# A change to a kernel

A Trainium2 kernel in raw Bass. Each change is traced through the code before it is run; then its result is given, and at the end why.

## The inputs

From the reference program:

~~~python
kernel_name = 'mk_flamingo_gated_d2_seqx_r8_46c3a9'
~~~

The reference program's inputs, by name, type and shape:

~~~text
x: float32 [16, 128, 256]
ctx_2048: float32 [16, 128, 256]
mask_Bx1x2048_fk1: float32 [16, 1, 256]
g_xattn: float32 [2]
g_ffn: float32 [2]
L0_xattn_Wq: float32 [128, 128]
L0_xattn_bq: float32 [128]
L0_xattn_Wk: float32 [128, 128]
L0_xattn_bk: float32 [128]
L0_xattn_Wv: float32 [128, 128]
L0_xattn_bv: float32 [128]
L0_ffn_gate_w: float32 [1024, 256]
L0_ffn_gate_b: float32 [1024]
L0_ffn_val_w: float32 [1024, 256]
L0_ffn_val_b: float32 [1024]
L0_ffn_out_w: float32 [256, 1024]
L0_ffn_out_b: float32 [256]
L1_xattn_q_w: float32 [256, 2048]
L1_xattn_q_b: float32 [2048]
L1_xattn_k_w: float32 [256, 2048]
L1_xattn_k_b: float32 [2048]
L1_xattn_v_w: float32 [256, 2048]
L1_xattn_v_b: float32 [2048]
L1_xattn_ki_w: float32 [256, 2048]
L1_xattn_ki_b: float32 [2048]
L1_xattn_vi_w: float32 [256, 2048]
L1_xattn_vi_b: float32 [2048]
L1_xattn_o_w: float32 [2048, 256]
L1_xattn_o_b: float32 [256]
L1_xattn_nq_s: float32 [2048]
L1_xattn_nkt_s: float32 [2048]
L1_xattn_nki_s: float32 [2048]
L1_ffn_positions: int32 [2, 128]
L1_ffn_ln1_w: float32 [256]
L1_ffn_ln2_w: float32 [256]
L1_ffn_q_w: float32 [3072, 256]
L1_ffn_kv_w: float32 [4160, 256]
L1_ffn_o_w: float32 [256, 2048]
L1_ffn_gate_w: float32 [16, 256]
L1_ffn_w1: float32 [16, 352, 256]
L1_ffn_w2: float32 [16, 256, 176]
L1_ffn_sh_gu_w: float32 [704, 256]
L1_ffn_sh_down_w: float32 [256, 352]
~~~

## The kernel

This version passes the check below. Parts that the changes do not touch are left out, as marked.

~~~python
import numpy as np
from contextlib import ExitStack
import concourse.bass as bass
from concourse import mybir
from concourse.bass import ds
F32 = mybir.dt.float32
F32R = mybir.dt.float32r
BF16 = mybir.dt.bfloat16
ALU = mybir.AluOpType
ACT = mybir.ActivationFunctionType
AX = mybir.AxisListType
P = 128
BATCHES, TOKENS, DIM = 16, 128, 256
# ... lines 14 to 20 left out
ROUND = 12582912.0
class Scope:
# ... lines 23 to 29 left out
    def sb(self, name, shape, dt=F32):
        return self.stack.enter_context(self.nc.sbuf_tensor(f"{self.tag}_{name}", shape, dt))
    def ps(self, name, shape, dt=F32):
        return self.stack.enter_context(self.nc.psum_tensor(f"{self.tag}_{name}", shape, dt))
    def sem(self, name):
        self.sems.append(self.nc.alloc_semaphore(f"{self.tag}_{name}"))
        return self.sems[-1]
def after(eng, sem, value):
    if not (isinstance(value, int) and value <= 0):
        eng.wait_ge(sem, value)
# ... lines 40 to 50 left out
def make_resident(nc, stack, io):
    x = stack.enter_context(nc.sbuf_tensor("x_sb", [P, BATCHES, DIM], F32))
    ident = stack.enter_context(nc.sbuf_tensor("ident", [P, P], F32))
# ... lines 54 to 64 left out
def attend_channels(nc, res, io, gate):
    x_sb, ident = res["x"], res["ident"]
    with ExitStack() as stack:
# ... lines 68 to 89 left out
        xn = s.sb("xn", [P, 2, DIM])
# ... lines 91 to 110 left out
        add = s.sb("add", [P, DIM])
# ... lines 112 to 136 left out
        rden_ready, x_done = s.sem("rden_ready"), s.sem("x_done")
        heads = nc.dram_tensor("a_heads", (2, 2, P, DIM), F32, kind="Internal").ap()
        U = A_HEADS
        ALL = BATCHES * U
        FIRST = 4
        SLOTS = range(-U, ALL + 4 * U)
# ... lines 143 to 189 left out
        with nc.Block() as block:
            @block.sync
            def _(sp):
                lo, rest = slice(0, FIRST), slice(FIRST, BATCHES)
                sp.dma_start(x_sb[:, lo, :], io["x"][lo].rearrange("b p n -> p b n")).then_inc(ld_x[0], 16)
# ... lines 195 to 198 left out
                sp.dma_start(x_sb[:, rest, :], io["x"][rest].rearrange("b p n -> p b n")).then_inc(ld_x[1], 16)
                sp.dma_start(g[:, :], gate.broadcast_to([P, 1])).then_inc(ld_g, 16)
# ... lines 201 to 234 left out
            def _(pool):
# ... lines 236 to 241 left out
                def centre(b):
# ... lines 243 to 246 left out
                    pool.tensor_tensor(xm[:, b % 2, :], xn[:, b % 2, :], tm[:, b, :], ALU.mult).then_inc(xm_ready, 1)
# ... lines 248 to 262 left out
                def close(b):
# ... lines 264 to 266 left out
                    pool.tensor_tensor(add[:, :], num[:, b % 2, :], rden[:, :], ALU.mult).then_inc(x_done, 1)
                    pool.wait_ge(x_done, 3 * b + 1)
                    pool.tensor_tensor(add[:, :], add[:, :], tgm[:, b % 2, :], ALU.mult).then_inc(x_done, 1)
                    pool.wait_ge(x_done, 3 * b + 2)
                    pool.tensor_tensor(x_sb[:, b, :], x_sb[:, b, :], add[:, :], ALU.add).then_inc(x_done, 1)
# ... lines 272 to 289 left out
            def _(act):
                lo, rest = slice(0, FIRST), slice(FIRST, BATCHES)
                act.dma_start(tm[:, lo, :].rearrange("p b n -> p (b n)"),
                              io["mask"][:, 0:FIRST * DIM].broadcast_to([P, FIRST * DIM])).then_inc(ld_m[0], 16)
# ... lines 294 to 302 left out
                act.activation(wh[:, :], wraw[:, :], ACT.Copy).then_inc(w_hi, 1)
                act.wait_ge(ld_b, 32)
                act.activation(bhi[:, :], braw[:, :], ACT.Copy).then_inc(b_hi, 1)
                act.wait_ge(ld_e, 16)
                act.activation(mhi[:, :], mraw[:, :], ACT.Copy).then_inc(m_hi, 1)
                def normal_x(b):
                    act.wait_ge(nbias_ready, 2 if b >= FIRST else 1)
                    after(act, xm_ready, b - 1)
                    act.activation(xn[:, b % 2, :], x_sb[:, b, :], ACT.Identity, scale=rstd[:, b:b + 1],
                                   bias=nbias[:, b:b + 1]).then_inc(xn_ready, 1)
# ... lines 313 to 317 left out
                def round_piece(b, kind, part):
# ... lines 319 to 324 left out
                    act.activation(hi[:, part, :, :], proj[bank_of(b, kind, part)][:, :, :], ACT.Copy).then_inc(hi_s, 1)
                def read_v(b):
# ... lines 327 to 329 left out
                    act.activation(vT[:, b % A_BUFS, :, :, 0:A_HD],
                                   proj[bank_of(b, "v", 0)][:, :, 0:P].rearrange("p t (h d) -> p t h d", h=A_HEADS),
                                   ACT.Copy).then_inc(v_ready, 1)
                def read_maxima(b):
# ... lines 334 to 337 left out
                    act.activation(mT[:, b % 2, :], s1[use % S1_BANKS][0:A_HEADS, 0, :], ACT.Copy, scale=-1.0)\
                        .then_inc(mT_ready, 1)
                def gated_mask(b):
                    act.wait_ge(ld_m[b >= FIRST], 16)
                    after(act, x_done, 3 * (b - 2) + 2)
                    act.activation(tgm[:, b % 2, :], tm[:, b, :], ACT.Copy, scale=tg[:, 0:1]).then_inc(tgm_ready, 1)
                def exponential(w):
# ... lines 345 to 349 left out
                    act.activation(prob[:, w % PR, :, :], s2[w % 2][:, :, :], ACT.Exp, scale=1.0 / A_ROOT)\
                        .then_inc(prob_ready, 1)
                def copy_out(b, half):
# ... lines 353 to 355 left out
                    act.activation(osb[:, b % 2, 2 * half:2 * half + 2, :], out[:, :, :], ACT.Copy)\
                        .then_inc(out_copied, 1)
                for t in SLOTS:
# ... lines 359 to 374 left out
            def _(pe):
# ... lines 376 to 454 left out
                for t in SLOTS:
# ... lines 456 to 473 left out
            def _(dve):
                def statistics(a, b, base):
                    for n in range(a, b):
                        dve.bn_stats(stats[:, n, :], x_sb[:, n, :]).then_inc(ln_own, 1)
# ... lines 478 to 490 left out
                dve.tensor_tensor(wl[:, :], wraw[:, :], wh[:, :].bitcast(F32), ALU.subtract).then_inc(w_lo, 1)
# ... lines 492 to 512 left out
                def take_max(b, u):
# ... lines 514 to 517 left out
                    dve.tensor_reduce(mx[:, b % 2, :, h], s1[s1_use(b, u) % S1_BANKS][:, :, :], AX.X, ALU.max)\
                        .then_inc(max_ready, 1)
                def invert(b, k):
                    c = slice(P * k, P * k + P)
                    dve.wait_ge(moved[b % 2], 32 * (b // 2 + 1))
                    after(dve, x_done, 3 * (b - 1) + 1)
                    dve.reciprocal(rden[:, c], den[:, b % 2, c]).then_inc(rden_ready, 1)
                for t in SLOTS:
# ... lines 526 to 534 left out
                dve.wait_ge(x_done, 3 * BATCHES)
def bit_linear_ffn(nc, res, gate_w, val_w, out_w, bias, bias_part, out_b, gate, blank_rows):
    x_sb, ident = res["x"], res["ident"]
    HID = 4 * DIM
# ... lines 539 to 544 stand in the diff
        tmp = s.sb("tmp", [P, 3, KT * HID])
        junk = s.sb("junk", [P, KT * HID])
        back = s.sb("back", [P, 1])
        wq = s.sb("wq", [P, 3, KT * HID], BF16)
        braw = s.sb("braw", [3, 2, HID])
        bpart = s.sb("bpart", [3, 1])
        bcoef = s.sb("bcoef", [3, 2])
        bneg = s.sb("bneg", [3, 2, HID], F32R)
        brow = s.sb("brow", [P, 2, HID], F32R)
# ... lines 554 to 564 left out
        gwt = s.sb("gwt", [P, 1])
# ... lines 566 to 570 left out
        xn = s.sb("xn", [P, BATCHES, DIM])
        gx = s.sb("gx", [P, BATCHES])
        rx = s.sb("rx", [P, BATCHES])
        sx = s.sb("sx", [P, BATCHES])
        sc = s.sb("sc", [P, 2, BATCHES])
        sparts = [s.sb(f"sparts{k}", [P, 2, n]) for k, n in enumerate((FIRST, BATCHES - FIRST))]
        sT = [s.sb(f"sT{k}", [2 * n, P]) for k, n in enumerate((FIRST, BATCHES - FIRST))]
        sraw = s.sb("sraw", [3, BATCHES * P])
        srow = s.sb("srow", [P, BATCHES * P], F32R)
        xr = s.sb("xr", [P, 2, DIM])
# ... lines 581 to 596 stand in the diff
        consts_ready, tanh_ready, obt_ready, warm_done = (s.sem(n) for n in ("consts", "tanh", "obt_r", "warm_d"))
        rows_blank = s.sem("rows_blank")
        ln_own, var_ready, rstd_ready, xn_ready = (s.sem(n) for n in ("ln_own", "var_r", "rstd_r", "xn_r"))
        gx_own, sx_ready, s_hi, s_lo = (s.sem(n) for n in ("gx_own", "sx_r", "s_hi", "s_lo"))
        sT_psum, sT_ready, srow_ready = (s.sem(n) for n in ("sT_psum", "sT_r", "srow_r"))
        wabs_ready, w_psum, w_own, rgw_ready = (s.sem(n) for n in ("wabs_r", "w_psum", "w_own", "rgw_r"))
        rounded, clipped, weights_ready = (s.sem(n) for n in ("rounded", "clipped", "weights_r"))
        coef_ready = s.sem("coef_r")
        bneg_ready, brow_ready, sc_ready, gwt_ready = (s.sem(n) for n in ("bneg_r", "brow_r", "sc_r", "gwt_r"))
        xr_ready, xq_ready, xT_psum, xT_ready = (s.sem(n) for n in ("xr_r", "xq_r", "xT_psum", "xT_r"))
        g_psum, v_psum, silu_ready, h_ready = (s.sem(n) for n in ("g_psum", "v_psum", "silu_r", "h_r"))
# ... lines 608 to 614 stand in the diff
        def part_of(n):
            return 1 if n < FIRST else 2
        with nc.Block() as block:
            @block.sync
            def _(sp):
                for k, w in enumerate((gate_w, val_w, out_w)):
                    sp.dma_start(raw[:, k, :], w).then_inc(ld_w[k], 16)
                sp.dma_start(braw[:, :, :].rearrange("p w n -> p (w n)"), bias).then_inc(ld_b, 16)
                sp.dma_start(bpart[:, :], bias_part).then_inc(ld_b, 16)
                sp.dma_start(g[:, :], gate.broadcast_to([P, 1])).then_inc(ld_b, 16)
                sp.dma_start(obb[:, :], out_b.broadcast_to([P, DIM])).then_inc(ld_b, 16)
                for k, (a, b) in enumerate(PARTS):
                    sp.wait_ge(sT_ready, k + 1)
# ... lines 628 to 633 stand in the diff
                pool.memset(ones[:, :], 1.0).then_inc(consts_ready, 1)
                pool.memset(back[:, :], ROUND).then_inc(consts_ready, 1)
                pool.tensor_copy(identb[:, :], ident[:, :]).then_inc(consts_ready, 1)
                pool.wait_ge(consts_ready, 4)
                for k, (a, b) in enumerate(PARTS):
                    pool.wait_ge(var_ready, k + 1)
                    pool.tensor_tensor(rstd[:, a:b], var[:, a:b], half[:, a:b], ALU.pow).then_inc(rstd_ready, 1)
                    if k == 0:
# ... lines 642 to 650 stand in the diff
                    act.wait_ge(ld_w[k], 16)
                    after(act, wabs_ready, k)
                    act.activation(junk[:, :], raw[:, k, :], ACT.Abs, accum_out=wabs[:, k:k + 1]).then_inc(wabs_ready, 1)
                def split_scale(k):
                    a, b = PARTS[k]
                    act.wait_ge(sx_ready, k + 1)
                    act.activation(sparts[k][:, 0, :].bitcast(F32R), sx[:, a:b], ACT.Copy).then_inc(s_hi, 1)
                def scale_rows(k):
                    a, b = PARTS[k]
                    act.wait_ge(ld_s, 48 * (k + 1))
                    act.wait_ge(rows_blank, 2)
                    act.activation(srow[0:3, P * a:P * b], sraw[:, P * a:P * b], ACT.Copy).then_inc(srow_ready, 1)
# ... lines 663 to 669 stand in the diff
                    act.activation(tmp[:, k, :], raw[:, k, :], ACT.Identity, scale=rgw[:, k:k + 1], bias=back[:, 0:1])\
                        .then_inc(rounded, 1)
                def negated_bias(k):
                    act.wait_ge(coef_ready, k + 1)
                    act.activation(bneg[:, k, :], braw[:, k, :], ACT.Copy, scale=bcoef[:, k:k + 1]).then_inc(bneg_ready, 1)
                def rounded_x(n):
                    act.wait_ge(sx_ready, part_of(n))
                    act.wait_ge(consts_ready, 4)
                    after(act, xq_ready, n - 1)
                    act.activation(xr[:, n % 2, :], xn[:, n, :], ACT.Identity, scale=sx[:, n:n + 1], bias=back[:, 0:1])\
                        .then_inc(xr_ready, 1)
                def turned_x(n):
                    act.wait_ge(xT_psum, n + 1)
                    after(act, v_psum, 2 * (n - 2))
                    act.activation(xqT[:, n % 3, :, :], xT_ps[:, :, :], ACT.Copy).then_inc(xT_ready, 1)
                def silu(n, c):
                    if c == 0:
                        act.wait_ge(sc_ready, part_of(n))
                    act.wait_ge(g_psum, 2 * n + c + 1)
                    after(act, h_ready, 2 * (n - 1) + c + 1)
                    act.activation(gs[:, HALF * c:HALF * c + HALF], gv[c][:, :], ACT.Silu, scale=sc[:, 0, n:n + 1])\
                        .then_inc(silu_ready, 1)
                def rounded_h(n, c):
# ... lines 693 to 699 stand in the diff
                    after(act, o_psum, n)
                    act.activation(hqT[:, :, :], hT_ps[:, :, :], ACT.Copy).then_inc(hT_ready, 1)
                absolute(0)
                split_scale(0)
                rounded_x(0)
                absolute(1)
                turned_scale(0)
# ... lines 707 to 719 stand in the diff
                scaled_weights(1)
                negated_bias(1)
                scale_rows(0)
                absolute(2)
                act.wait_ge(tanh_ready, 1)
                act.activation(obt[:, :], obb[:, :], ACT.Copy, scale=tg[:, 0:1]).then_inc(obt_ready, 1)
                rounded_x(2)
                turned_x(1)
                act.activation(warm[:, :], back[:, :], ACT.Silu).then_inc(warm_done, 1)
                split_scale(1)
                for n in SLOTS:
                    if known(n + 1):
                        silu(n + 1, 0)
                        silu(n + 1, 1)
                    if n == -1:
# ... lines 735 to 749 stand in the diff
                    pe.wait_ge(consts_ready, 4)
                    pe.wait_ge(wabs_ready, k + 1)
                    after(pe, w_own, 2 * k)
                    pe.matmul(w_ps[:, k:k + 1], ones[:, :], wabs[:, k:k + 1], start=True, stop=True).then_inc(w_psum, 1)
                def turn_scale(k):
                    a, b = PARTS[k]
# ... lines 756 to 762 stand in the diff
                    after(pe, xT_ready, n)
                    for k in range(KT):
                        mm = pe.transpose(xT_ps[:, k, :], xq[:, n % 2, P * k:P * k + P], identb[:, :])
                    mm.then_inc(xT_psum, 1)
                def branch(n, w):
# ... lines 768 to 770 left out
                    for c in range(2):
                        o = gv[2 * w + c]
                        after(pe, (silu_ready, h_ready)[w], 2 * (n - 1) + c + 1)
                        for k in range(KT):
                            col = HID * k + HALF * c
                            pe.matmul(o[:, :], xqT[:, n % 3, k, :], wq[:, w, col:col + HALF],
                                      start=(k == 0), stop=False)
                        if c == 0:
                            pe.wait_ge(srow_ready, part_of(n))
# ... lines 780 to 787 left out
                        mm = pe.transpose(hT_ps[:, k, :], hq[:, P * k:P * k + P], identb[:, :])
                    mm.then_inc(hT_psum, 1)
                def project(n):
                    pe.wait_ge(hT_ready, n + 1)
# ... lines 792 to 800 stand in the diff
                turn_scale(0)
                weight_sum(1)
                for n in SLOTS:
                    if known(n + 1):
# ... lines 805 to 807 left out
                    if known(n + 2):
                        branch(n + 2, 0)
                    if known(n - 1):
                        project(n - 1)
                    if known(n + 3):
# ... lines 813 to 815 left out
                    if known(n):
                        turn_h(n)
            @block.vector
            def _(dve):
                def statistics(a, b):
                    base = 2 * a
                    for n in range(a, b):
                        dve.bn_stats(stats[:, n, :], x_sb[:, n, :]).then_inc(ln_own, 1)
# ... lines 824 to 828 left out
                def normalise(k):
                    a, b = PARTS[k]
                    dve.wait_ge(rstd_ready, k + 1)
                    for n in range(a, b):
                        dve.tensor_scalar(xn[:, n, :], x_sb[:, n, :], mv[:, n, 0:1], rstd[:, n:n + 1],
                                          ALU.subtract, ALU.mult).then_inc(xn_ready, 1)
                    dve.wait_ge(xn_ready, b)
                    dve.tensor_reduce(gx[:, a:b], xn[:, a:b, :], AX.X, ALU.max, apply_absolute_value=True)\
# ... lines 837 to 842 left out
                    dve.tensor_scalar(sx[:, a:b], rx[:, a:b], 127.0, None, ALU.mult).then_inc(sx_ready, 1)
                def scale_rest(k):
                    a, b = PARTS[k]
                    dve.wait_ge(s_hi, k + 1)
                    dve.wait_ge(sx_ready, k + 1)
                    dve.tensor_tensor(sparts[k][:, 1, :], sx[:, a:b], sparts[k][:, 0, :], ALU.subtract).then_inc(s_lo, 1)
                def weight_scale(k):
                    dve.wait_ge(w_psum, k + 1)
                    dve.tensor_scalar(gw[:, k:k + 1], w_ps[:, k:k + 1], 1.0 / (DIM * HID), 1e-5, ALU.mult, ALU.max)\
# ... lines 852 to 855 left out
                def clip_weights(k):
                    dve.wait_ge(rounded, k + 1)
                    dve.tensor_scalar(tmp[:, k, :], tmp[:, k, :], ROUND - 1.0, ROUND + 1.0, ALU.max, ALU.min)\
                        .then_inc(clipped, 1)
                    dve.wait_ge(clipped, k + 1)
                    dve.tensor_scalar(wq[:, k, :], tmp[:, k, :], ROUND, None, ALU.subtract).then_inc(weights_ready, 1)
# ... lines 862 to 865 left out
                def bias_rows(k):
                    dve.wait_ge(bneg_ready, k + 1)
                    dve.wait_ge(rows_blank, 2)
                    dve.scalar_tensor_tensor(brow[0:3, k, :], braw[:, k, :], rgw[0:3, k:k + 1], bneg[:, k, :].bitcast(F32),
                                             ALU.mult, ALU.add).then_inc(brow_ready, 1)
                def token_scales(k):
                    a, b = PARTS[k]
                    dve.wait_ge(w_own, 4)
                    dve.wait_ge(sx_ready, k + 1)
                    dve.tensor_scalar(sc[:, 0, a:b], gx[:, a:b], gw127[:, 0:1], None, ALU.mult)
                    dve.tensor_scalar(sc[:, 1, a:b], gx[:, a:b], gw127[:, 1:2], None, ALU.mult).then_inc(sc_ready, 1)
                def quantise_x(n):
                    dve.wait_ge(xr_ready, n + 1)
                    after(dve, xT_psum, n - 1)
                    dve.tensor_scalar(xq[:, n % 2, :], xr[:, n % 2, :], ROUND, 127.0, ALU.subtract, ALU.min)\
                       .then_inc(xq_ready, 1)
                def hidden(n, c):
# ... lines 883 to 902 stand in the diff
                    after(dve, hT_psum, n)
                    dve.tensor_scalar(hq[:, cols], hr[:, cols], ROUND, 127.0, ALU.subtract, ALU.min).then_inc(hq_ready, 1)
                def add_out(n):
# ... lines 906 to 912 stand in the diff
                normalise(0)
                scale_rest(0)
                weight_scale(0)
                bias_coefficient(0)
# ... lines 917 to 929 left out
                dve.wait_ge(w_own, 6)
                dve.wait_ge(tanh_ready, 1)
                dve.tensor_tensor(gwt[:, :], gw[:, 2:3], tg[:, :], ALU.mult).then_inc(gwt_ready, 1)
                dve.wait_ge(gwt_ready, 1)
# ... lines 934 to 949 stand in the diff
HEADS, HD = 16, 128
INNER = HEADS * HD
GB = 4
# ... lines 953 to 956 left out
def prepare_tokens(nc, x_sb, ident, xn, xTh, xTl, eps, weight=None, centre=False, fetch=None, saved=None):
    with ExitStack() as stack:
# ... lines 959 to 965 left out
        turned = [s.ps(f"turned{k}", [P, KT, 2, P]) for k in range(4)]
# ... lines 967 to 970 left out
        with nc.Block() as block:
            @block.sync
            def _(sp):
                if weight is not None:
                    sp.dma_start(wb[:, :], weight.broadcast_to([P, DIM])).then_inc(ld, 16)
# ... lines 976 to 986 left out
            def _(pe):
                for m in range(PAIRS):
                    pe.wait_ge(xn_ready, 2 * m + 2)
                    after(pe, lo_ready, m - 3)
                    for b in range(2):
                        for k in range(KT):
                            mm = pe.transpose(turned[m % 4][:, k, b, :], xn[:, 2 * m + b, P * k:P * k + P], ident[:, :])
                    mm.then_inc(turned_psum, 1)
            @block.scalar
            def _(act):
                for m in range(PAIRS):
                    act.wait_ge(turned_psum, m + 1)
                    act.activation(xTh[:, :, 2 * P * m:2 * P * m + 2 * P],
                                   turned[m % 4][:, :, :, :].rearrange("p k b t -> p k (b t)"), ACT.Copy)\
                        .then_inc(hi_ready, 1)
            @block.vector
            def _(dve):
                def statistics(n):
                    for b in range(BATCHES):
                        dve.bn_stats(stats[:, b, :], x_sb[:, b, :]).then_inc(own, 1)
# ... lines 1007 to 1011 left out
                if centre:
# ... lines 1013 to 1016 left out
                    for b in range(BATCHES):
                        dve.tensor_scalar(x_sb[:, b, :], x_sb[:, b, :], mv[:, b, 0:1], rstd[:, b:b + 1],
                                          ALU.subtract, ALU.mult).then_inc(own, 1)
# ... lines 1020 to 1031 left out
                def normalise(b):
                    if weight is None:
                        dve.tensor_scalar(xn[:, b, :], x_sb[:, b, :], mv[:, b, 0:1], rstd[:, b:b + 1],
                                          ALU.subtract, ALU.mult).then_inc(xn_ready, 1)
                    else:
                        dve.scalar_tensor_tensor(xn[:, b, :], x_sb[:, b, :], rstd[:, b:b + 1], wb[:, :],
# ... lines 1038 to 1040 left out
                for m in range(PAIRS):
# ... lines 1042 to 1045 left out
                    cols = slice(2 * P * m, 2 * P * m + 2 * P)
                    dve.tensor_tensor(xTl[:, :, cols], turned[m % 4][:, :, :, :].rearrange("p k b t -> p k (b t)"),
                                      xTh[:, :, cols].bitcast(F32), ALU.subtract).then_inc(lo_ready, 1)
def row_norms(nc, ident, xn, xTh, xTl, cTh, cTl, rqs, nrqs, rkb, wT, ctx_sb, raw, loads, x_sb, ob, g):
    with ExitStack() as stack:
        s = Scope(nc, stack, "r")
        GW = DIM + 2
        ORDER = (1, 0)
        gh = s.sb("gh", [P, 2, KT, GW], F32R)
# ... lines 1055 to 1066 left out
        g_ps = [s.ps(f"g{k}", [P, GW]) for k in range(2)]
        bb_ps = s.ps("bb_ps", [P, 2])
        y_ps = [s.ps(f"y{k}", [P, GW]) for k in range(2)]
        b_ps = [s.ps(f"b{k}", [P, P]) for k in range(2)]
        ld_w, ld_c, ld_ct, ld_b = loads
        tg = s.sb("tg", [P, 1])
        tanh_ready, ob_ready, x_done = s.sem("tanh_ready"), s.sem("ob_ready"), s.sem("x_done")
# ... lines 1074 to 1079 left out
        with nc.Block() as block:
# ... lines 1081 to 1089 left out
            def _(act):
# ... lines 1091 to 1093 left out
                act.activation(cTh[:, :, :], raw[:, :, :], ACT.Copy).then_inc(c_hi, 1)
                for n, w in enumerate(ORDER):
                    for k in range(KT):
                        act.wait_ge(g_psum, KT * n + k + 1)
                        act.activation(gh[:, w, k, :], g_ps[k][:, :], ACT.Copy).then_inc(g_hi, 1)
                for b in range(BATCHES):
                    act.wait_ge(b_psum, b + 1)
                    act.activation(rkb[:, b, :], b_ps[b % 2][:, :], ACT.Copy).then_inc(rkb_ready, 1)
            @block.tensor
            def _(pe):
# ... lines 1104 to 1115 left out
                for m, w in enumerate(ORDER):
# ... lines 1117 to 1120 left out
                    for b in range(BATCHES):
                        y = y_ps[n % 2]
                        cols = slice(P * b, P * b + P)
                        after(pe, y_read, 2 * (n - 1))
                        for k in range(KT):
                            pe.matmul(y[:, :], th[:, k, cols], gh[:, w, k, :], start=(k == 0), stop=False)
                            pe.matmul(y[:, :], th[:, k, cols], gl[:, w, k, :], start=False, stop=False)
                            mm = pe.matmul(y[:, :], tl[:, k, cols], gh[:, w, k, :], start=False, stop=(k == KT - 1))
# ... lines 1129 to 1135 left out
            def _(dve):
# ... lines 1137 to 1139 left out
                dve.tensor_reduce(bsum[:, :], bsq[:, :, :], AX.X, ALU.add).then_inc(bsum_ready, 1)
# ... lines 1141 to 1143 left out
                for b in range(BATCHES):
                    dve.tensor_tensor(x_sb[:, b, :], x_sb[:, b, :], ob[:, :], ALU.add).then_inc(x_done, 1)
                dve.wait_ge(c_hi, 1)
                dve.tensor_tensor(cTl[:, :, :], raw[:, :, :], cTh[:, :, :].bitcast(F32), ALU.subtract).then_inc(c_lo, 1)
                for m, w in enumerate(ORDER):
                    for k in range(KT):
                        dve.wait_ge(g_hi, KT * m + k + 1)
                        dve.tensor_tensor(gl[:, w, k, :], g_ps[k][:, :], gh[:, w, k, :].bitcast(F32), ALU.subtract)\
# ... lines 1152 to 1183 left out
                dve.wait_ge(x_done, BATCHES)
# ... lines 1185 to 1205 left out
def attend_tokens(nc, tag, x_sb, ident, q_parts, kv_parts, first, cols, gate, rowmul, rqs, nrqs):
    normed = cols is not None
    QC = 4 * HD
    with ExitStack() as stack:
# ... lines 1210 to 1256 left out
        def known(t):
            return not isinstance(t, int) or 0 <= t < UNITS * QUADS
# ... lines 1259 to 1265 left out
        with nc.Block() as block:
            @block.sync
            def _(sp):
                if normed:
                    sp.dma_start(allb[:, :, :], cols).then_inc(ld_b, 16)
                    sp.dma_start(g[:, :], gate.broadcast_to([P, 1])).then_inc(ld_b, 16)
# ... lines 1272 to 1293 left out
            def _(act):
# ... lines 1295 to 1297 left out
                def split_qk(i, h):
# ... lines 1299 to 1304 left out
                    act.activation(wqkv_h[:, 0:2, :, c], raw_qk[:, :, :, c], ACT.Copy).then_inc(wqk_hi, 1)
# ... lines 1306 to 1310 left out
                def split_o(i, h):
# ... lines 1312 to 1316 left out
                    act.activation(wo_h[:, h, :], raw_vo[:, DIM * h:DIM * h + DIM], ACT.Copy).then_inc(wo_hi, 1)
# ... lines 1318 to 1326 left out
                def exponentials(t, k):
                    g_, p = k // 4, k % 2
                    act.wait_ge(nb_ready, t + 1)
                    for b in range(GB):
                        r = GB * g_ + b
                        ins = act.activation(prob[:, p, b, :], prob[:, p, b, :], ACT.Exp, bias=nb[:, p, b:b + 1],
                                             scale=rqs[:, r:r + 1], accum_out=sums[:, p, b:b + 1])
                    ins.then_inc(exp_ready, 1)
                def copy_pT(t, k):
                    act.wait_ge(pT_psum, t + 1)
                    after(act, oT_psum, t - 1)
                    act.activation(pT[:, k % 2, :, :], pT_ps[:, :, :], ACT.Copy).then_inc(pT_ready, 1)
                def round_oT(t, k):
                    act.wait_ge(oT_psum, t + 1)
                    after(act, acc_psum, t - 1)
                    if normed:
                        ins = act.activation(oT_h[:, k % 2, :, :], oT_ps[:, :, :], ACT.Identity,
                                             bias=bv[:, k % 4:k % 4 + 1])
# ... lines 1345 to 1374 left out
            def _(pool):
                def split_v(i):
                    pool.wait_ge(wv_hi, i + 1)
                    pool.tensor_tensor(wqkv_l[:, 2, :, :], raw_vo[:, :].rearrange("p (k c) -> p k c", k=KT),
                                       wqkv_h[:, 2, :, :].bitcast(F32), ALU.subtract).then_inc(wv_lo, 1)
# ... lines 1380 to 1489 left out
            def _(dve):
# ... lines 1491 to 1542 left out
                def shift(t, k):
# ... lines 1544 to 1550 left out
                    dve.tensor_reduce(mx[:, p, :], prob[:, p, :, :], AX.X, ALU.max).then_inc(mx_ready, 1)
# ... lines 1552 to 1565 left out
                def add_group(i, k):
# ... lines 1567 to 1569 left out
                    dve.tensor_tensor(x_sb[:, b, :], x_sb[:, b, :], acc[:, :, :], ALU.add).then_inc(x_added, 1)
# ... lines 1571 to 1608 left out
def text_free_attention(nc, res, ctx_in, ctxT, wqT, wkT, w, cols, key_norm, out_b, gate):
    x_sb, ident = res["x"], res["ident"]
    with ExitStack() as stack:
# ... lines 1612 to 1620 left out
        with ExitStack() as inner:
            i = Scope(nc, inner, "ci")
            xn = i.sb("xn", [P, BATCHES, DIM])
# ... lines 1624 to 1629 left out
            def fetch(sp):
# ... lines 1631 to 1634 left out
                sp.dma_start(ob[:, :], out_b.broadcast_to([P, DIM])).then_inc(ld_b, 16)
                sp.dma_start(g[:, :], gate.broadcast_to([P, 1])).then_inc(ld_b, 16)
# ... lines 1637 to 1642 left out
QHD = 192
PAIRS_ALL = BATCHES * TOKENS * TOPK
SLOT_TILES = PAIRS_ALL // P + EXPERTS - 1
META = 2 * EXPERTS
ROW = DIM + META
# ... lines 1648 to 1654 left out
TABLE = 80
PLANE = BATCHES * TOKENS
PLANES = 2
Y_BUFS = 4
class ExpertWeights:
# ... lines 1660 to 1676 left out
    def split_lo(self, dve, big, e):
        c = 2 * W_COLS * e
        dve.wait_ge(self.w_hi, e + 1)
        dve.tensor_tensor(big[:, c + W_COLS:c + 2 * W_COLS], self.raw[:, e % RAW_BUFS, :],
                          big[:, c:c + W_COLS].bitcast(F32), ALU.subtract).then_inc(self.w_lo, 1)
def sort_and_share(nc, x_sb, ident, first, big, ln2, gate_w, gu_w, down_w, consts, gate, slots, filled):
# ... lines 1683 to 1696 left out
    with ExitStack() as stack:
# ... lines 1698 to 1757 left out
        with nc.Block() as block:
            @block.sync
            def _(sp):
                sp.dma_start(wb[:, :], ln2.broadcast_to([P, DIM])).then_inc(ld_n, 16)
# ... lines 1762 to 1764 left out
                sp.dma_start(g[:, :], gate.broadcast_to([P, 1])).then_inc(ld_t, 16)
# ... lines 1766 to 1774 left out
            def _(pool):
# ... lines 1776 to 1787 left out
                pool.wait_ge(filled, 32)
# ... lines 1789 to 1875 left out
            def _(act):
# ... lines 1877 to 1881 left out
                def round_hid(t):
# ... lines 1883 to 1885 left out
                    act.activation(hid_h[r, t % 2, :], hid[r, t % 2, :], ACT.Copy).then_inc(hid_hi, 1)
                act.wait_ge(ld_g, 16)
                act.activation(gw[:, :, 0, :], raw_g[:, :, :], ACT.Copy).then_inc(gw_hi, 1)
                for m in range(PAIRS):
                    act.wait_ge(turned_psum, m + 1)
                    act.activation(xTh[:, :, 2 * P * m:2 * P * m + 2 * P],
                                   turned[m % 4][:, :, :, :].rearrange("p k b t -> p k (b t)"), ACT.Copy).then_inc(x_hi, 1)
                act.wait_ge(ld_s, 32)
                act.activation(gu_hf, raw_gu[:, :], ACT.Copy).then_inc(sh_hi, 1)
# ... lines 1895 to 1912 left out
            def _(dve):
# ... lines 1914 to 1921 left out
                def rest_x(m):
                    dve.wait_ge(x_hi, m + 1)
                    cols = slice(2 * P * m, 2 * P * m + 2 * P)
                    dve.tensor_tensor(xTl[:, :, cols], turned[m % 4][:, :, :, :].rearrange("p k b t -> p k (b t)"),
                                      xTh[:, :, cols].bitcast(F32), ALU.subtract).then_inc(x_lo, 1)
                def hidden(t):
                    p, r = t % 2, slice(0, width(t % SH_TILES))
                    dve.wait_ge(silu_ready, t + 1)
                    dve.wait_ge(u_psum, t + 1)
                    after(dve, hid_lo, t - 1)
                    dve.tensor_tensor(hid[r, p, :], silu[r, p, :], u_ps[p][r, :], ALU.mult).then_inc(hid_ready, 1)
# ... lines 1933 to 2044 left out
def routed_experts(nc, x_sb, ident, first, big, before, slots, results, out):
    X_BUFS, D_BUFS = 6, 8
    with ExitStack() as stack:
# ... lines 2048 to 2067 left out
        xT_psum, x_hi, x_lo = s.sem("xT_psum"), s.sem("x_hi"), s.sem("x_lo")
# ... lines 2069 to 2085 left out
        with nc.Block() as block:
# ... lines 2087 to 2205 left out
            def _(dve):
# ... lines 2207 to 2222 left out
                def hidden(t):
                    dve.wait_ge(silu_ready, t + 1)
                    dve.wait_ge(picked, t + 1)
                    after(dve, hT_psum, t - 1)
                    dve.scalar_tensor_tensor(hid[:, t % 2, :], silu[:, t % 2, :], wd[:, t % D_BUFS, 0:1],
                                             gu_ps[t % 2][:, EXPERT_HID:2 * EXPERT_HID], ALU.mult, ALU.mult)\
                       .then_inc(hid_ready, 1)
# ... lines 2230 to 2258 left out
def expert_layer(nc, res, w, ln1, gate_w, ln2, gu_w, down_w, expert_w, expert_d, consts, slots, results, filled, gate, out):
    x_sb, ident = res["x"], res["ident"]
    before = nc.dram_tensor("x_before", (BATCHES, TOKENS, DIM), F32, kind="Internal").ap()
    scale = float(QHD) ** -0.5
    with ExitStack() as inner:
# ... lines 2264 to 2271 left out
        with nc.Block() as block:
# ... lines 2273 to 2276 left out
            def _(pool):
# ... lines 2278 to 2281 left out
                pool.affine_select(out=causal[:, :, :], in_=causal[:, :, :], compare_op=ALU.is_ge,
                                   fill=-1.0e9 / scale, base=0, pattern=[[0, GB], [-1, TOKENS]],
                                   channel_multiplier=1).then_inc(blank, 1)
        quads = QuadWeights(nc, inner, "dw", w, None)
        with nc.sbuf_tensor("d_xn1", [P, BATCHES, DIM], F32) as xn:
# ... lines 2287 to 2295 left out
def gated_layers(nc, io, out):
    with ExitStack() as stack:
        res = make_resident(nc, stack, io)
        s = Scope(nc, stack, "fill")
        filled = s.sem("filled")
        slots = nc.dram_tensor("slot_rows", (TABLE * P, ROW), F32, kind="Internal").ap()
        results = nc.dram_tensor("slot_results", (PLANES * PLANE + Y_BUFS * P, DIM), F32, kind="Internal").ap()
# ... lines 2303 to 2398 left out
~~~

## The check

Each version is built for the chip and then run in the instruction-level simulator with its race detector on. The run must end, and the outputs must be finite and agree with the reference within bounds. A version can fail by a data race, a semaphore race, a deadlock, NaN or inf, wrong values, a read of memory that it has not written, or a refusal by the build. The simulator fills memory that was never written with NaN and refuses most reads of bytes that still belong to an earlier tile. The race detector takes semaphore waits and drains, with what follows from them, as order. Queue order serves between TensorE's matmuls and transposes, except in the row-tile case below; on another engine it does not order a compute instruction's write after an earlier compute instruction's read, whatever the distance. It also counts as data races, when nothing orders them, two engines on one PSUM bank and 32-partition quadrant, reads included; two matmuls from different row tiles of one tiling mode into one bank and quadrant; and two Pool instructions in which different Q7 cores both read or both write the same 16 partitions, the cores being counted from each operand's start partition. A wait on an engine's compute instruction covers its earlier compute instructions. Most reads of SBUF or PSUM bytes last written under another tensor's name are refused, padding included.

## Change 1, to the kernel above

~~~diff
--- before.py
+++ after.py
@@ -539,6 +539,7 @@
     HT = HID // P
     HALF = HID // 2
     FIRST = 4
+    POOLED = 4
     with ExitStack() as stack:
         s = Scope(nc, stack, "b")
         raw = s.sb("raw", [P, 3, KT * HID])
@@ -581,16 +582,16 @@
         xq = s.sb("xq", [P, 2, DIM], BF16)
         xqT = s.sb("xqT", [P, 3, KT, P], BF16)
         gs = s.sb("gs", [P, HID])
-        h = s.sb("h", [P, HID])
+        h = s.sb("h", [P, 2, HID])
         gh = s.sb("gh", [P, 3])
         hr = s.sb("hr", [P, HID])
         hq = s.sb("hq", [P, HID], BF16)
         hqT = s.sb("hqT", [P, HT, P], BF16)
-        so = s.sb("so", [P, 2])
+        so = s.sb("so", [P, 3])
         gv = [s.ps(f"gv{k}", [P, HALF]) for k in range(4)]
         hT_ps = s.ps("hT", [P, HT, P], BF16)
         xT_ps = s.ps("xT", [P, KT, P], BF16)
-        o_ps = s.ps("o", [P, DIM])
+        o_ps = s.ps("o", [P, 2, DIM])
         w_ps = s.ps("w", [P, 4])
         ld_w = [s.sem(f"ld_w{k}") for k in range(3)]
         ld_b, ld_s = s.sem("ld_b"), s.sem("ld_s")
@@ -608,7 +609,7 @@
         gh_own, gh_ready, so_ready = (s.sem(n) for n in ("gh_own", "gh_r", "so_r"))
         hr_ready, hq_ready, hT_psum, hT_ready = (s.sem(n) for n in ("hr_r", "hq_r", "hT_psum", "hT_r"))
         o_psum, x_biased, x_done = (s.sem(n) for n in ("o_psum", "x_biased", "x_done"))
-        SLOTS = range(-3, BATCHES + 1)
+        SLOTS = range(-3, BATCHES + 2)
         PARTS = ((0, FIRST), (FIRST, BATCHES))
         def known(n):
             return 0 <= n < BATCHES
@@ -628,6 +629,13 @@
                     for row, lo in enumerate((0, 1, 0)):
                         sp.dma_start(sraw[row:row + 1, P * a:P * b].rearrange("o (b t) -> o b t", t=P),
                                      sT[k][lo * (b - a):lo * (b - a) + b - a, :]).then_inc(ld_s, 16)
+                slots, results, fill, filled = blank_rows
+                sp.dma_start(slots.rearrange("(u r) n -> u r n", r=Y_BUFS * P),
+                             fill.unsqueeze(0).broadcast_to([TABLE // Y_BUFS, Y_BUFS * P, ROW])).then_inc(filled, 16)
+                zeroed = PLANES * PLANE + Y_BUFS * P
+                sp.dma_start(results.rearrange("(u r) n -> u r n", r=Y_BUFS * P),
+                             fill[:, 0:DIM].unsqueeze(0).broadcast_to([zeroed // (Y_BUFS * P), Y_BUFS * P, DIM]))\
+                  .then_inc(filled, 16)
             @block.gpsimd
             def _(pool):
                 pool.memset(half[:, :], -0.5).then_inc(consts_ready, 1)
@@ -642,9 +650,23 @@
                         pool.memset(srow[:, :].bitcast(F32), 0.0).then_inc(rows_blank, 1)
                         pool.memset(brow[:, :, :].bitcast(F32), 0.0).then_inc(rows_blank, 1)
                 pool.wait_ge(obt_ready, 1)
-                for n in range(BATCHES):
+                def biased(n):
                     pool.wait_ge(xn_ready, n + 1)
                     pool.tensor_tensor(x_sb[:, n, :], x_sb[:, n, :], obt[:, :], ALU.add).then_inc(x_biased, 1)
+                def quantised(n):
+                    pool.wait_ge(sx_ready, part_of(n))
+                    pool.wait_ge(xq_ready, n - 1)
+                    pool.tensor_scalar(xr[:, n % 2, :], xn[:, n, :], sx[:, n:n + 1], ROUND, ALU.mult, ALU.add)\
+                        .then_inc(xr_ready, 1)
+                    pool.wait_ge(xr_ready, n + 1)
+                    pool.wait_ge(xT_psum, n - 1)
+                    pool.tensor_scalar(xq[:, n % 2, :], xr[:, n % 2, :], ROUND, 127.0, ALU.subtract, ALU.min)\
+                        .then_inc(xq_ready, 1)
+                for n in range(POOLED):
+                    biased(n)
+                for n in range(POOLED, BATCHES):
+                    quantised(n)
+                    biased(n)
             @block.scalar
             def _(act):
                 def absolute(k):
@@ -663,7 +685,7 @@
                 def turned_scale(k):
                     a, b = PARTS[k]
                     act.wait_ge(sT_psum, k + 1)
-                    act.activation(sT[k][:, :], o_ps[0:2 * (b - a), 0:P], ACT.Copy).then_inc(sT_ready, 1)
+                    act.activation(sT[k][:, :], o_ps[0:2 * (b - a), 0, 0:P], ACT.Copy).then_inc(sT_ready, 1)
                 def scaled_weights(k):
                     act.wait_ge(rgw_ready, k + 1)
                     act.wait_ge(consts_ready, 4)
@@ -693,7 +715,7 @@
                     cols = slice(HALF * c, HALF * c + HALF)
                     act.wait_ge(gh_ready, n + 1)
                     after(act, hq_ready, 2 * (n - 1) + c + 1)
-                    act.activation(hr[:, cols], h[:, cols], ACT.Identity, scale=gh[:, 2:3], bias=back[:, 0:1])\
+                    act.activation(hr[:, cols], h[:, n % 2, cols], ACT.Identity, scale=gh[:, 2:3], bias=back[:, 0:1])\
                         .then_inc(hr_ready, 1)
                 def turned_h(n):
                     act.wait_ge(hT_psum, n + 1)
@@ -707,13 +729,6 @@
                 scaled_weights(0)
                 rounded_x(1)
                 act.wait_ge(ld_b, 64)
-                slots, results, fill, filled = blank_rows
-                act.dma_start(slots.rearrange("(u r) n -> u r n", r=Y_BUFS * P),
-                              fill.unsqueeze(0).broadcast_to([TABLE // Y_BUFS, Y_BUFS * P, ROW])).then_inc(filled, 16)
-                zeroed = PLANES * PLANE + Y_BUFS * P
-                act.dma_start(results.rearrange("(u r) n -> u r n", r=Y_BUFS * P),
-                              fill[:, 0:DIM].unsqueeze(0).broadcast_to([zeroed // (Y_BUFS * P), Y_BUFS * P, DIM]))\
-                   .then_inc(filled, 16)
                 act.activation(tg[:, :], g[:, :], ACT.Tanh).then_inc(tanh_ready, 1)
                 negated_bias(0)
                 turned_x(0)
@@ -735,15 +750,15 @@
                         scaled_weights(2)
                         turned_scale(1)
                         scale_rows(1)
-                    if known(n + 4) and n >= -1:
-                        rounded_x(n + 4)
+                    if known(n - 1):
+                        turned_h(n - 1)
                     if known(n):
                         rounded_h(n, 0)
                         rounded_h(n, 1)
+                    if n == -1:
+                        rounded_x(3)
                     if known(n + 3) and n >= -1:
                         turned_x(n + 3)
-                    if known(n):
-                        turned_h(n)
             @block.tensor
             def _(pe):
                 def weight_sum(k):
@@ -756,7 +771,7 @@
                     pe.wait_ge(s_hi, k + 1)
                     pe.wait_ge(s_lo, k + 1)
                     after(pe, sT_ready, k)
-                    pe.transpose(o_ps[0:2 * (b - a), 0:P], sparts[k][:, :, :].rearrange("p k b -> p (k b)"),
+                    pe.transpose(o_ps[0:2 * (b - a), 0, 0:P], sparts[k][:, :, :].rearrange("p k b -> p (k b)"),
                                  ident[:, :]).then_inc(sT_psum, 1)
                 def turn_x(n):
                     pe.wait_ge(xq_ready, n + 1)
@@ -792,9 +807,9 @@
                     if n == 0:
                         pe.wait_ge(weights_ready, 3)
                         pe.wait_ge(sT_ready, 2)
-                    after(pe, x_done, n)
+                    after(pe, x_done, n - 1)
                     for k in range(HT):
-                        mm = pe.matmul(o_ps[:, :], hqT[:, k, :], wq[:, 2, DIM * k:DIM * k + DIM],
+                        mm = pe.matmul(o_ps[:, n % 2, :], hqT[:, k, :], wq[:, 2, DIM * k:DIM * k + DIM],
                                        start=(k == 0), stop=(k == HT - 1))
                     mm.then_inc(o_psum, 1)
                 weight_sum(0)
@@ -883,20 +898,20 @@
                     cols = slice(HALF * c, HALF * c + HALF)
                     if c == 0:
                         dve.wait_ge(sc_ready, part_of(n))
-                        after(dve, hr_ready, 2 * n)
+                        after(dve, hr_ready, 2 * (n - 1))
                     dve.wait_ge(silu_ready, 2 * n + c + 1)
                     dve.wait_ge(v_psum, 2 * n + c + 1)
-                    dve.scalar_tensor_tensor(h[:, cols], gv[2 + c][:, :], sc[:, 1, n:n + 1], gs[:, cols],
+                    dve.scalar_tensor_tensor(h[:, n % 2, cols], gv[2 + c][:, :], sc[:, 1, n:n + 1], gs[:, cols],
                                              ALU.mult, ALU.mult).then_inc(h_ready, 1)
                 def largest(n):
                     dve.wait_ge(h_ready, 2 * n + 2)
-                    dve.tensor_reduce(gh[:, 0:1], h[:, :], AX.X, ALU.max, apply_absolute_value=True).then_inc(gh_own, 1)
+                    dve.tensor_reduce(gh[:, 0:1], h[:, n % 2, :], AX.X, ALU.max, apply_absolute_value=True).then_inc(gh_own, 1)
                     dve.wait_ge(gh_own, 2 * n + 1)
                     dve.tensor_scalar(gh[:, 1:2], gh[:, 0:1], 1e-5, 1.0 / 127.0, ALU.max, ALU.mult).then_inc(gh_own, 1)
                     dve.wait_ge(gh_own, 2 * n + 2)
                     dve.reciprocal(gh[:, 2:3], gh[:, 1:2]).then_inc(gh_ready, 1)
-                    after(dve, x_done, n - 1)
-                    dve.tensor_tensor(so[:, n % 2:n % 2 + 1], gh[:, 1:2], gwt[:, :], ALU.mult).then_inc(so_ready, 1)
+                    after(dve, x_done, n - 2)
+                    dve.tensor_tensor(so[:, n % 3:n % 3 + 1], gh[:, 1:2], gwt[:, :], ALU.mult).then_inc(so_ready, 1)
                 def quantise_h(n, c):
                     cols = slice(HALF * c, HALF * c + HALF)
                     dve.wait_ge(hr_ready, 2 * n + c + 1)
@@ -906,7 +921,7 @@
                     dve.wait_ge(so_ready, n + 1)
                     dve.wait_ge(o_psum, n + 1)
                     dve.wait_ge(x_biased, n + 1)
-                    dve.scalar_tensor_tensor(x_sb[:, n, :], o_ps[:, :], so[:, n % 2:n % 2 + 1], x_sb[:, n, :],
+                    dve.scalar_tensor_tensor(x_sb[:, n, :], o_ps[:, n % 2, :], so[:, n % 3:n % 3 + 1], x_sb[:, n, :],
                                              ALU.mult, ALU.add).then_inc(x_done, 1)
                 statistics(*PARTS[0])
                 statistics(*PARTS[1])
@@ -934,16 +949,16 @@
                 for n in SLOTS[2:]:
                     if known(n):
                         largest(n)
-                    if known(n - 1):
-                        add_out(n - 1)
-                    if known(n + 3):
+                    if known(n + 1):
+                        hidden(n + 1, 0)
+                        hidden(n + 1, 1)
+                    if known(n - 2):
+                        add_out(n - 2)
+                    if 0 <= n + 3 < POOLED:
                         quantise_x(n + 3)
                     if known(n):
                         quantise_h(n, 0)
                         quantise_h(n, 1)
-                    if known(n + 1):
-                        hidden(n + 1, 0)
-                        hidden(n + 1, 1)
                     if n == -1:
                         clip_weights(2)
                 dve.wait_ge(x_done, BATCHES)
~~~

### Trace

1. Hunks in order.
- `POOLED = 4` is added.
- `h` becomes [P, 2, HID], `so` [P, 3] and `o_ps` [P, 2, DIM], which is 2 × 256 × 4 = 2048 bytes per partition.
- `SLOTS` ends at BATCHES + 1 instead of BATCHES.
- The two `filled` DMAs move from the act queue to the end of the sp queue.
- Pool gains `biased` and `quantised`; `quantised` covers n = 4..15, writes `xr` and `xq`, and increments `xr_ready` and `xq_ready`.
- `turned_scale`, `turn_scale`, `project` and `add_out` index `o_ps` by slot. `rounded_h`, `hidden` and `largest` index `h` by n % 2.
- In the act loop, `rounded_x(n + 4)` becomes only `rounded_x(3)` at n == -1, placed after `scale_rows(1)`; `turned_h` becomes `turned_h(n - 1)`.
- `project` waits `x_done` n - 1. `hidden` waits `hr_ready` 2(n-1). The `so` write waits `x_done` n - 2.
- In the DVE loop, `hidden(n + 1)` moves ahead, `add_out` becomes n - 2, and `quantise_x` is limited to n + 3 < 4.

2. Moved DMAs. They read `fill` and write `slots` and `results`, and increment `filled` twice by 16. The later `pool.wait_ge(filled, 32)` still counts both. On sp they sit behind `sp.wait_ge(sT_ready, k + 1)` for k = 1, which act supplies through `turned_scale(1)`. No act instruction in this function's printed lines waits on `filled`, so no cycle forms.

3. `h` with two slots. Does `hidden(n)` overwrite `h[:, n % 2]` while n-2 is still read? `rounded_h(n-2)` on act is covered by `after(dve, hr_ready, 2 * (n - 1))`. `largest(n-2)` read it before `gh_ready`, on which `rounded_h(n-2)` waited. For n = 2 the value is 2, both halves of n = 0. Ordered.

4. `gh` lost the stricter `hr_ready, 2 * n` wait ahead of `largest(n)`. Can `largest(n)` rewrite `gh[:, 2:3]` while act still scales with it for n-1? In DVE slot n-1, `quantise_h(n-1, 1)` waits `hr_ready` 2(n-1)+2 = 2n, before `largest(n)` in the next slot. The `so` read of `gh[:, 1:2]` for n-1 is followed by reduce(n), whose `gh_own` wait covers earlier DVE work. Both uses are protected.

5. `so` with three slots. Writing n overwrites n-3, last read by `add_out(n-3)`. That add makes `x_done` n-2, which is the wait. For n = 3 it waits 1, as needed.

6. Slot walk for a cycle. In DVE slot -1, `hidden(0, c)` now precedes `quantise_x(2)`. It needs `silu(0, c)`, which act issues first in slot -1, and `v_psum` from PE's branch of n = 0, w = 1. That call lies in left-out lines 805 to 807, presumably before `turn_x(n + 3)` (lines 813 to 815). In slot 16 PE runs `project(15)` after act's `turned_h(15)`, and DVE's `add_out(15)` runs in slot 17. The ends agree, and no cycle shows in the printed lines.

7. Now `xr_ready`, which has two producers: act for n = 0..3 and Pool for n = 4..15. Its waits count samples: `dve.wait_ge(xr_ready, n + 1)`. Must act's fourth increment come before Pool's first? Pool's `quantised(4)` waits `sx_ready` 2 and `xq_ready` 3, then writes `xr[:, 0, :]` and increments. `xq_ready` 3 comes from `quantise_x(2)`, which needs `xr_ready` 3, hence only `rounded_x(2)`.

8. Pool's earlier waits do not help. `obt_ready` is incremented by act before `rounded_x(2)`. `biased(0..3)` waits `xn_ready`, a DVE count. `sx_ready` is DVE's too. None follows `rounded_x(3)`.

9. Act's side of the pair. `rounded_x(3)` waits `sx_ready`, `consts_ready` and `xq_ready` 2, and sits on the queue behind `scaled_weights(2)`, `turned_scale(1)` and `scale_rows(1)`. The last waits `act.wait_ge(ld_s, 48 * (k + 1))` = 96, which needs sp's three DMAs after `sT_ready` 2. The Trainium skill's DMA page puts a DMA's fixed cost near 2 µs. Meanwhile DVE needs only `silu(0, 0)` and `silu(0, 1)`, issued before that stall, plus the v branch, to reach `quantise_x(2)`. Nothing orders Pool's increment after act's, and Pool arriving first is plausible in actual timing.

10. The count in that case. `xr_ready` stands at 3 after `rounded_x(2)`; Pool makes it 4 for sample 4. `quantise_x(3)` waits `xr_ready` 4 and can be released by Pool although `xr[:, 1, :]` still holds sample 1. In the other order act's increment meets it. One wait, two increments unordered with each other. Pool's own next wait is 5, so it holds until act's increment arrives, and there is no hang.

11. `xq_ready` repeats the pattern. Pool's `xq` write for n = 4 waits `xr_ready` 5 and `xT_psum` 3, neither of which requires DVE's `quantise_x(3)`. PE's `turn_x(3)` waits `xq_ready` 4, which either Pool's or DVE's increment can meet. From quantised(5) onward Pool's `xq_ready` wait is 4, which its own increment may also satisfy.

12. `o_ps` slots. Both slots make one 2 KiB bank if the tensor starts on a bank. `project(n)` waits `x_done` n - 1, so `add_out(n-1)` may be reading slot (n-1) % 2 while PE writes slot n % 2. For n = 1 the wait is 0. PE's other wait, `hT_ready` 2, leads back to `quantise_h(1)` in DVE slot 1, but `add_out(0)` comes in slot 2. Nothing orders the pair, and the Trainium skill's PSUM page makes disjoint columns of one bank and quadrant a collision. This is a second fault, a data race, in slot 2. The start flag clearing the bank's bits does no harm, since the previous group is complete by then.

13. Weighing. The `xq_ready` fault stands at slot 0, before the first `project(1)` against `add_out(0)` pair. Both exist whatever the timing, since each lacks an ordering edge. The earlier one is expected to be reported, a semaphore race; the bank conflict is the alternative if data races are reported first.

Verdict before the run: it fails with a semaphore race (chance of passing: 3 in 100).

### Result

The version failed with a data race.

~~~text
RaceCondition: Single-core race (core 0)
READ(b_xr) without proper synchronization with prior op WRITE(b_xr) which is Pool instruction #175, but this READ is only synchronized with Pool instructions through #167.
Prior Instruction I-5940 :  PL TensorScalarPtr wait:S[b_xq_r]>=4 out=[dt.float32@b_xr_set+256:[[512, 128], [1, 256]]] in=[dt.float32@b_xn_set+1280:[[4096, 128], [1, 256]], dt.float32@b_sx_set+5:[[16, 128], [1, 1]], 12582912] op0=AluOpType.mult reverse0=False op1=AluOpType.add reverse1=False apply_transpose=False is_tensor_scalar_addr=False is_scalar_tensor_tensor=False is_tensor_tensor_scan=False negate_second_output=False  update:S[b_xr_r]++1
Current Instruction I-7321 : DVE TensorScalarPtr wait:S[b_xT_psum]>=2 out=[dt.bfloat16@b_xq_set+256:[[512, 128], [1, 256]]] in=[dt.float32@b_xr_set+256:[[512, 128], [1, 256]], 12582912, 127] op0=AluOpType.subtract reverse0=False op1=AluOpType.min reverse1=False apply_transpose=False is_tensor_scalar_addr=False is_scalar_tensor_tensor=False is_tensor_tensor_scan=False negate_second_output=False  update:S[b_xq_r]++1
~~~

## Trying a fix

Step 11 found it: Pool's `b_xq_r` >= 4 write (`xn` +1280, `sx` +5) is `quantised(5)`, unordered with `quantise_x(3)`'s read of `b_xr` +256. Pool must await the fourth `xq_ready` before sample 4. Step 12's shared bank needs `x_done` n.

~~~diff
--- before.py
+++ after.py
@@ -656,5 +656,5 @@
                 def quantised(n):
                     pool.wait_ge(sx_ready, part_of(n))
-                    pool.wait_ge(xq_ready, n - 1)
+                    pool.wait_ge(xq_ready, max(n - 1, POOLED))
                     pool.tensor_scalar(xr[:, n % 2, :], xn[:, n, :], sx[:, n:n + 1], ROUND, ALU.mult, ALU.add)\
                         .then_inc(xr_ready, 1)
@@ -808,5 +808,5 @@
                         pe.wait_ge(weights_ready, 3)
                         pe.wait_ge(sT_ready, 2)
-                    after(pe, x_done, n - 1)
+                    after(pe, x_done, n)
                     for k in range(HT):
                         mm = pe.matmul(o_ps[:, n % 2, :], hqT[:, k, :], wq[:, 2, DIM * k:DIM * k + DIM],
~~~

Pool cannot touch either semaphore until `quantise_x(3)` has finished, so the first four counts belong to act and DVE alone. `project(n)` then follows `add_out(n - 1)`, which keeps PE and DVE apart in the bank. The new waits could close a cycle: `add_out(n - 1)` now follows `hidden(n + 2)`, whose v branch is likely issued before `project(n)`, in the left-out lines. The slot walk finds no cycle, so a pass is likely. Chance of passing: 86 in 100.

The patched version passed the check.

The run confirms that both patched waits together end the reported race without a deadlock; neither was tested alone, and the patched version was not run on a chip. The `xq_ready` wait cures the fault. The `x_done` wait gives up the overlap of `project(n)` with `add_out(n - 1)`, so the second slot of `o_ps` buys nothing. Keeping that overlap would take a second output tensor in another bank, and the printed lines do not show that a bank is free.

## Why change 1 failed

The deciding rule, from the code and the message: a count does not prove that the reader has finished where a second engine's increments can fill it before the reader's own. Before the change act alone wrote `xr`, and its `after(act, xq_ready, n - 1)` counted increments of DVE alone, the reader.

A chip would be harmed: the engines are ordered only by semaphores, the Trainium skill's overview states, so `quantise_x(3)` may quantise sample 5.

The trace in hindsight. Step 11 stood on the fault: "From quantised(5) onward Pool's `xq_ready` wait is 4, which its own increment may also satisfy." The value holds at n = 5 only, since the wait is n - 1. It stopped there, so "Step 11 found it" in the try says too much: the step names the weak wait but not the overwritten bytes. Following that wait to the write it guards, `xr[:, n % 2, :]` with 5 % 2 = 1, and asking who last reads slot 1 gives `quantise_x(3)`, unordered.

Step 13 assumed that a shared counter would be reported as a semaphore race before the unprotected bytes. Nothing printed sets that order. The double increment of step 10 is in the code too, but the message does not report it, and the early release that step 10 draws from it is false. Before `quantise_x(3)` in slot 0, DVE's `hidden(1, 0)` and `hidden(1, 1)` wait `silu_ready` 3 and 4. Act issues `silu(1, c)` in slot 0, after `rounded_x(3)` in slot -1, so act's write of sample 3 comes before that read whichever engine's increment meets the `xr_ready` wait. Pool's increment was still ordered neither after that wait nor after act's fourth increment, but act's own four increments already meet that wait.

The bank conflict of step 12 is also unordered in the failing version's printed lines: `project(1)` waits `x_done` 0, and `add_out(0)` follows `quantise_h(1)` on DVE. It was not reported. The patched version adds the missing wait before any run could show whether the detector would name it, and raw bank placement is not printed.

To carry over. When work on a rotating buffer is split between two engines that increment one semaphore, recount each wait with the waiter's own increments included. Then name the last reader of the slot about to be overwritten and check that the count cannot be reached without it.
